# A change to a kernel

A Trainium2 kernel in raw Bass. Each change is traced through the code before it is run; then its result is given, and at the end why.

## The inputs

From the reference program:

~~~python
kernel_name = 'mk_sandwich_d1_jaxref_r8_dd99a0'
~~~

The reference program's inputs, by name, type and shape:

~~~text
L0_attn_hidden_states: float32 [16, 512, 128]
L0_attn_Wq: float32 [128, 1024]
L0_attn_Wk: float32 [128, 256]
L0_attn_Wv: float32 [128, 256]
L0_attn_Wo: float32 [1024, 128]
L0_attn_Wg1: float32 [128, 16]
L0_attn_Wg2: float32 [16, 256]
L0_attn_bg2: float32 [256]
L0_attn_g_norm_weight: float32 [64]
L0_ffn_router_w: float32 [8, 128]
L0_ffn_router_b: float32 [8]
L0_ffn_gate_w: float32 [8, 512, 128]
L0_ffn_up_w: float32 [8, 512, 128]
L0_ffn_down_w: float32 [8, 128, 512]
~~~

## The kernel

This version passes the check below. Parts that the changes do not touch are left out, as marked.

~~~python
from contextlib import ExitStack
import numpy as np
import concourse.bass as bass
from concourse import mybir
P = 128
F32 = mybir.dt.float32
U32 = mybir.dt.uint32
I32 = mybir.dt.int32
BF16 = mybir.dt.bfloat16
ALU = mybir.AluOpType
ACT = mybir.ActivationFunctionType
LOG_EXP = "natural_log_exp_and_others"
SILU = "silu_and_others"
AX = mybir.AxisListType.X
D = 64
C = 64
HID = 128
LOW = 16
PAIRS = 2
R = 4
E = 8
# ... lines 22 to 28 stand in the diff
C_IDENT, C_MASK, C_TRI, C_IOTA, C_SCAN = 0, 128, 192, 320, 328
C_EPS_HEAD, C_EPS_LN = C_SCAN + 1024, C_SCAN + 1025
C_BASE = C_SCAN + 1026
C_ONES = C_BASE + 8
# ... lines 33 to 42 stand in the diff
    NT = L // P
# ... lines 44 to 50 stand in the diff
            return ctx.enter_context(nc.sbuf_tensor(name, shape, dt))
        def ps(name, shape):
            return ctx.enter_context(nc.psum_tensor(name, shape, F32))
# ... lines 54 to 61 stand in the diff
        wv_sb = sb("wv_sb", [P, 2 * PAIRS * D])
        wo_sb = sb("wo_sb", [P, PAIRS * R, HID])
# ... lines 64 to 71 left out
        wgate_sb = sb("wgate_sb", [P, E, FF])
        wup_sb = sb("wup_sb", [P, E, FF])
        wdown_sb = sb("wdown_sb", [P, E, FB, HID])
        ident = cst[:, C_IDENT:C_IDENT + P]
# ... lines 76 to 81 stand in the diff
        zeros = sb("zeros", [P, PAD_ROWS, XW])
        xa = sb("xa", [P, NT, HID])
# ... lines 84 to 91 stand in the diff
        step_log = sb("step_log", [P, PAIRS, NC])
        step = sb("step", [P, PAIRS, NC])
        qT = sb("qT", [P, PAIRS, NC, R, C])
        kT = sb("kT", [P, PAIRS, NC, P])
# ... lines 96 to 98 left out
        S_mid = sb("S_mid", [P, NC, PAIRS, P])
# ... lines 100 to 104 left out
        last_rows = flat[:, 0:2 * NT * XW].rearrange("p (k t w) -> p k t w", k=2, t=NT)
        on = flat[:, 6 * PAIRS * L:6 * PAIRS * L + 8 * P].rearrange("p (b k v) -> p b k v", b=2, k=4)
# ... lines 107 to 112 left out
        x1 = sb("x1", [P, NT, HID])
        x1n = sb("x1n", [P, 2, NT, XW])
# ... lines 115 to 118 left out
        top_f = sb("top_f", [P, NT, 8])
# ... lines 120 to 124 left out
        rowf = sb("rowf", [P, 2, NT])
        rowi = sb("rowi", [P, 2, NT], U32)
        last_rowi = sb("last_rowi", [P, 2, NT], U32)
        diff = sb("diff", [P, NT])
        ediff = sb("ediff", [P, NT])
# ... lines 130 to 136 stand in the diff
        til = sb("til", [P, E])
# ... lines 138 to 171 stand in the diff
        merge_bank = [pW[:, 0:HID], pJ[0][:, 0:HID], pW[:, 0:HID], pW[:, 0:HID]]
        def query_turn(n):
# ... lines 174 to 179 left out
        tail_ready = sem("tail_ready")
        goal_ready = sem("goal_ready")
        copied = sem("copied")
# ... lines 183 to 197 stand in the diff
        const_made = sem("const_made")
        xa_in = sem("xa_in")
        xr_in = sem("xr_in")
        x1_out = sem("x1_out")
# ... lines 202 to 246 left out
        x1_ready = sem("x1_ready")
# ... lines 248 to 273 left out
        scattered = sem("scattered")
        dve_step = sem("dve_step")
        counts_ready = sem("counts_ready")
# ... lines 277 to 279 left out
        xt_in = sem("xt_in")
        xt_psum = sem("xt_psum")
        xt_ready = sem("xt_ready")
        up_psum = sem("up_psum")
        silu_ready = sem("silu_ready")
# ... lines 285 to 298 stand in the diff
        def at_start(j):
            return isinstance(j, int) and j == 0
# ... lines 301 to 307 stand in the diff
            return ap.to_broadcast(list(shape))
        WEIGHTS = [(wq_sb, wq), (wk_sb, wk), (wv_sb, wv), (wo_sb, wo), (wg1_sb, wg1), (wg2_sb, wg2),
                   (bg2_sb, bg2), (gn_sb, gnorm), (rw_sb, rw), (rb_sb, rb.to_broadcast([P, E])), (cst, consts)]
        BIG = [(wgate_sb, wgate), (wup_sb, wup), (wdown_sb, wdown)]
# ... lines 312 to 324 stand in the diff
                sp.dma_start(xr[:], seq(xv, i)).then_inc(xr_in, 16)
                if ahead:
                    sp.wait_ge(xn_ready, (i + 2) * NT)
                    settle(sp)
                    sp.dma_start(xa[:], seq(xv, i + 2)).then_inc(xa_in, 16)
                if last:
                    sp.dma_start(xs_dram[E * CAP:E * CAP + ROWS].rearrange("(p t) h -> p t h", p=P),
                                 zeros[:, 0:2, :]).then_inc(pad_out, 16)
                    sp.wait_ge(ends_ready, 1)
                    for e in range(E):
# ... lines 335 to 343 stand in the diff
            with sp.Fori(1, S - 2) as i:
# ... lines 345 to 395 stand in the diff
            def norm_transposes(j, routed=False):
# ... lines 397 to 399 left out
                for t in range(NT):
                    last = tr(pW[:, t * P:(t + 1) * P], xn[:, t, :], ident)
# ... lines 402 to 583 left out
            def rows_transposed(t):
                pe.wait_ge(xt_in, t * 16 + 16)
                for k in range(2):
                    last = tr(pT[:, k * P:(k + 1) * P], xt[:, k, 0:HID], ident)
# ... lines 588 to 590 left out
            bank = [pA[0][:].rearrange("p a c -> p (a c)"), pA[1][:].rearrange("p a c -> p (a c)"),
                    pJ[0][:], pJ[1][:]]
            ybank = [pO[0][:, 0, :], pO[1][:, 0, :]]
            ends = [pe.value_load(cum_i[0:1, e:e + 1], min_val=e + 1, max_val=TILES) for e in range(E)]
            rows_transposed(0)
            for e in range(E):
                with pe.Fori(0 if e == 0 else ends[e - 1], ends[e]) as t:
# ... lines 598 to 604 left out
                    pe.wait_ge(y_ready, FIRST + t * 2)
                    for f in range(FB):
                        pe.wait_ge(h_ready, FIRST + t * FB + f + 1)
                        for k in range(2):
# ... lines 609 to 640 stand in the diff
            def eps(col):
                return cst[:, col:col + 1]
            def norm_rstd(j):
                act.wait_ge(xn_stat, j * 2 * NT + 2 * NT)
                a(lnv[:, 0, :], mv[:, 0, :, 1], ACT.Ln, bias=eps(C_EPS_LN)).then_inc(xn_lnv, 1)
# ... lines 646 to 809 left out
            total = act.value_load(cum_i[0:1, E - 1:E], min_val=2 * T // ROWS, max_val=TILES)
            bank = [pA[0][:].rearrange("p a c -> p (a c)"), pA[1][:].rearrange("p a c -> p (a c)"),
# ... lines 812 to 814 left out
            a(xtT[:], pT[:, 0:ROWS], ACT.Copy).then_inc(xt_ready, 1)
            def tile(t):
                for f in range(FB):
                    act.wait_ge(up_psum, t * FB + f + 1)
                    act.wait_ge(h_ready, FIRST + t * FB)
                    a(sil[:, f, :], bank[f][:, 0:ROWS], ACT.Silu).then_inc(silu_ready, 1)
# ... lines 821 to 854 stand in the diff
            def norm_stats(j):
                dve.wait_ge(xa_in, j * 16 + 16)
                if not at_start(j):
# ... lines 858 to 949 left out
            def chunks(i, more, routed):
# ... lines 951 to 954 left out
                for c in range(NC):
# ... lines 956 to 959 left out
                        gate_scan(i + 1, (c - 3) // 2)
# ... lines 961 to 967 stand in the diff
                            weigh(i - 1, x1n[:])
# ... lines 969 to 983 left out
            def router_stats(i, tiles=WHOLE):
# ... lines 985 to 991 left out
                for t in tiles:
                    v.bn_aggr(mv[:, 2, t, :], st[:, 2, t, :]).then_inc(r_aggr, 1)
            def last_residual(t):
# ... lines 995 to 1001 stand in the diff
                dve.wait_ge(r_rstd, n + 1)
                for t in tiles:
                    v.tensor_scalar(last_rows[:, 0, t, 0:HID], x1[:, t, :], mv[:, 2, t, 0:1], rstd[:, 2, t:t + 1],
                                    ALU.subtract, ALU.mult).then_inc(x1n_ready, 1)
            def choose(i, n, tiles=WHOLE):
                part = slice(tiles[0], tiles[-1] + 1)
# ... lines 1008 to 1024 left out
                for k in range(2):
                    v.tensor_tensor(pick[:, k, part, :], wide(iota8.unsqueeze(1), P, m, E),
                                    wide(top_f[:, part, k:k + 1], P, m, E), ALU.is_equal).then_inc(pick_ready, 1)
                dve.wait_ge(pick_ready, n * 2 + 2)
# ... lines 1029 to 1036 stand in the diff
                v.tensor_scalar(den[:, part], ediff[:, part], 1.0, None, ALU.add).then_inc(den_ready, 1)
                dve.wait_ge(den_ready, n + 1)
# ... lines 1039 to 1054 stand in the diff
                dve.wait_ge(base_ready, FIRST + n)
                v.tensor_tensor(place[:, part, :],
                                pJ[1][:, tiles[0] * E:(tiles[-1] + 1) * E].rearrange("p (t e) -> p t e", e=E),
                                wide(base[:].unsqueeze(1), P, m, E), ALU.add).then_inc(place_ready, 1)
                dve.wait_ge(place_ready, n + 1)
                v.tensor_tensor(base[:], base[:], pJ[1][:, NT * E:(NT + 1) * E], ALU.add).then_inc(base_ready, 1)
                v.tensor_tensor(placed[:, :, part, :], pick[:, :, part, :],
                                wide(place[:, part, :].unsqueeze(1), P, 2, m, E), ALU.mult).then_inc(placed_ready, 1)
                dve.wait_ge(placed_ready, n + 1)
# ... lines 1064 to 1069 stand in the diff
            v.tensor_copy(base[:], cst[:, C_BASE:C_BASE + E]).then_inc(const_made, 1)
            v.tensor_copy(goal[:].rearrange("p k t -> p (k t)"), cst[:, C_GOAL:C_GOAL + 8]).then_inc(const_made, 1)
            v.memset(zeros[:], 0.0).then_inc(const_made, 1)
# ... lines 1073 to 1079 stand in the diff
            for p in range(PAIRS):
                gate_scan(0, p)
# ... lines 1082 to 1089 left out
            with dve.Fori(1, S - 1) as i:
                turn(i, True)
# ... lines 1092 to 1098 stand in the diff
            weigh(S - 1, last_rows, HALVES[0])
# ... lines 1100 to 1106 stand in the diff
                ins.then_inc(dve_step, 1)
                dve.wait_ge(dve_step, steps[0])
# ... lines 1109 to 1112 left out
            link(v.tensor_scalar(til_i[:], cnt_i[:], ROWS.bit_length() - 1, None, ALU.arith_shift_right))
            link(v.tensor_copy(til[:], til_i[:]))
# ... lines 1115 to 1169 stand in the diff
            def norm_apply(j):
# ... lines 1171 to 1210 left out
            def residual(i, t):
                pool.wait_ge(an_ready, i * NT + t + 1)
                settle(pool)
# ... lines 1214 to 1220 stand in the diff
                g.tensor_tensor(x1[:, t, :], an[:, t, :], xr[:, t, :], ALU.add).then_inc(x1_ready, 1)
            def copy_rows(i):
                pool.wait_ge(x1n_ready, FIRST + i * NT + NT)
                settle(pool)
                g.tensor_copy(x1n[:, 1, :, 0:HID], x1n[:, 0, :, 0:HID]).then_inc(copied, 1)
                pool.wait_ge(copied, i + 1)
                settle(pool)
            def scatter(i):
# ... lines 1229 to 1234 stand in the diff
                        g.indirect_dma_start(out=xs_dram, in_=x1n[:, k, t, :], in_offset=None,
                                             out_offset=bass.IndirectOffsetOnAxis(ap=rowi[:, k, t:t + 1], axis=0))\
                            .then_inc(scattered, 16)
            def scatter_last(n, tiles):
                pool.wait_ge(tail_ready, (S - 1 + n) * 2 + 2)
                settle(pool)
# ... lines 1241 to 1246 stand in the diff
                        g.indirect_dma_start(out=xs_dram, in_=last_rows[:, k, t, :], in_offset=None,
                                             out_offset=bass.IndirectOffsetOnAxis(ap=last_rowi[:, k, t:t + 1], axis=0))\
                            .then_inc(scattered, 16)
            def scattered_all(i):
                pool.wait_ge(scattered, (i + 1) * (16 * 2 * NT))
# ... lines 1252 to 1282 left out
            turn(S - 1, True, False)
# ... lines 1284 to 1329 stand in the diff
    g = {n.removeprefix("L0_"): np.asarray(a) for n, a in inputs.items()}
    x = np.ascontiguousarray(g["attn_hidden_states"])
    cap = x.shape[0] * x.shape[1] + ROWS
# ... lines 1333 to 1339 left out
    c[:, C_EPS_LN] = LN_EPS
    c[:, C_BASE:C_BASE + E] = np.arange(E) * cap
# ... lines 1342 to 1348 stand in the diff
        "wk": g["attn_Wk"].reshape(HID, PAIRS, P),
# ... lines 1350 to 1369 left out
~~~

## The check

Each version is built for the chip and then run in the instruction-level simulator with its race detector on. The run must end, and the outputs must be finite and agree with the reference within bounds. A version can fail by a data race, a semaphore race, a deadlock, NaN or inf, wrong values, a read of memory that it has not written, or a refusal by the build. The simulator fills memory that was never written with NaN and refuses most reads of bytes that still belong to an earlier tile.

## Change 1, to the kernel above

~~~diff
--- before.py
+++ after.py
@@ -22,7 +22,8 @@
 FF = 512
 FB = FF // P
 ROWS = 256
-XW = HID + 2
+GATE, PART, GOAL, X1 = HID, HID + 1, HID + 2, HID + 3
+XW = X1 + HID
 NORM_EPS = 1e-6
 LN_EPS = 1e-5
 GATE_NORMALIZER = 16.0
@@ -33,10 +34,10 @@
 C_GOAL = C_ONES + 8
 C_PAD = C_GOAL + 8
 PAD_ROWS = 6
-TJ = 8
-DEEP = 4
-ACT_TILES = 6
-C_END = C_PAD + PAD_ROWS
+TILES_MOST = 72
+NEWTON = 3
+C_TNUM = C_PAD + 2 * PAD_ROWS
+C_END = C_TNUM + TILES_MOST + 1
 def build(nc, x, wq, wk, wv, wo, wg1, wg2, bg2, gnorm, rw, rb, wgate, wup, wdown, consts, out):
     S, L, _ = x.shape
     NC = L // C
@@ -44,7 +45,7 @@
     T = S * L
     CAP = T + ROWS
     TILES = 2 * T // ROWS + E
-    TC = T // P // TJ
+    assert TILES == TILES_MOST
     ctx = ExitStack()
     with ctx:
         def sb(name, shape, dt=F32):
@@ -54,8 +55,7 @@
         def sem(name):
             return ctx.enter_context(nc.semaphore(name))
         xs_dram = nc.dram_tensor("expert_rows", (E * CAP + ROWS, XW), F32).ap()
-        ys_dram = nc.dram_tensor("expert_out", (2 * T + ROWS, HID), F32).ap()
-        x1_dram = nc.dram_tensor("after_attention", (T, HID), F32).ap()
+        ys_dram = nc.dram_tensor("expert_out", (E * CAP, HID), F32).ap()
         cst = sb("cst", [P, C_END])
         wq_sb = sb("wq_sb", [P, PAIRS, R, P])
         wk_sb = sb("wk_sb", [P, PAIRS, P])
@@ -76,6 +76,7 @@
         causal = cst[:, C_MASK:C_MASK + C]
         iota8 = cst[:, C_IOTA:C_IOTA + E]
         ones_row = cst[:, C_ONES:C_ONES + E]
+        tnum = cst[0:1, C_TNUM:C_TNUM + TILES + 1]
         in_chunk = cst[:, C_SCAN:C_SCAN + 1024]
         tri = sb("tri", [P, P], BF16)
         ones = sb("ones", [P, P], BF16)
@@ -84,8 +85,8 @@
         xr = sb("xr", [P, NT, HID])
         xn = sb("xn", [P, NT, HID])
         xnT = sb("xnT", [P, L])
-        arena = sb("arena", [P, TC, TJ, HID])
-        flat = arena[:].rearrange("p n j h -> p (n j h)")
+        arena = sb("arena", [P, 6 * PAIRS * L + 8 * P])
+        flat = arena[:]
         def gate_view(n):
             return flat[:, n * PAIRS * L:(n + 1) * PAIRS * L].rearrange("p (a l) -> p a l", a=PAIRS)
         absz, relz, run, rel, grow, shrink = (gate_view(n) for n in range(6))
@@ -130,7 +131,7 @@
         den = sb("den", [P, NT])
         gts = sb("gts", [P, 2, NT])
         goal = sb("goal", [P, 2, NT])
-        later = sb("later", [P, 2, NT])
+        early = sb("early", [P, 2, NT])
         cnt = sb("cnt", [P, E])
         cnt_i = sb("cnt_i", [P, E], I32)
         til_i = sb("til_i", [P, E], I32)
@@ -138,34 +139,37 @@
         cum = sb("cum", [P, E])
         cum_i = sb("cum_i", [P, E], U32)
         end_i = sb("end_i", [P, E], U32)
-        xt = sb("xt", [P, 2, XW])
+        tge = flat[0:1, 4096:4096 + (TILES + 1) * E].rearrange("p (t e) -> p t e", e=E)
+        tmul = flat[0:1, 5120:5120 + (TILES + 1) * E].rearrange("p (t e) -> p t e", e=E)
+        rest_i = sb("rest_i", [P, 1], U32)
+        te = sb("te", [1, TILES + 1])
+        tprev = sb("tprev", [1, TILES + 1])
+        trow = sb("trow", [1, TILES + 1])
+        trow_i = sb("trow_i", [1, TILES + 1], U32)
+        xt = sb("xt", [P, 2, GOAL])
         tail_next = sb("tail_next", [P, 2, 2])
         tail = sb("tail", [P, 2, 2])
         xtT = sb("xtT", [P, ROWS])
         y = sb("y", [P, 2, HID])
         sil = kJ[:].rearrange("p n a j -> p (n a j)")[:, 0:FB * ROWS].rearrange("p (f n) -> p f n", f=FB)
         hT = vJ[:].rearrange("p n a j -> p (n a j)")[:, 0:FB * ROWS].rearrange("p (f n) -> p f n", f=FB)
-        tst = sb("tst", [P, 2, TJ, 6])
-        tmv = sb("tmv", [P, DEEP, TJ, 2])
-        tln = sb("tln", [P, 2, TJ])
-        trs = sb("trs", [P, DEEP, TJ])
-        tmr = sb("tmr", [P, 2, TJ])
-        toff = sb("toff", [P, DEEP, TJ])
-        W = TJ * HID
-        def pieces(*homes):
-            return [home[:, k * W:(k + 1) * W] for home in homes for k in range(home.shape[1] // W)]
-        ya = pieces(qT[:].rearrange("p a n r c -> p (a n r c)"), kT[:].rearrange("p a n j -> p (a n j)"),
-                    S_mid[:].rearrange("p n a j -> p (n a j)"))
-        yb = pieces(wgate_sb[:].rearrange("p e f -> p (e f)"), wup_sb[:].rearrange("p e f -> p (e f)"))
+        partner = sb("partner", [P, 2, HID])
+        total_y = sb("total_y", [P, 2, HID])
+        done = sb("done", [P, 2, HID])
+        late = sb("late", [P, 2, XW - GOAL])
+        goal_i = sb("goal_i", [P, 2, 1], U32)
+        fst = sb("fst", [P, 2, 6])
+        fmv = sb("fmv", [P, 2, 2])
+        fve = sb("fve", [P, 2])
+        fvh = sb("fvh", [P, 2])
+        fbits = sb("fbits", [P, 2], I32)
+        fres = sb("fres", [P, 2, 2])
+        frs = sb("frs", [P, NEWTON + 1, 2])
         pA = [ps(f"pA{n}", [P, PAIRS, R * C]) for n in range(2)]
         pO = [ps(f"pO{n}", [P, 4, P]) for n in range(2)]
         pJ = [ps(f"pJ{n}", [P, 512]) for n in range(2)]
         pT = ps("pT", [P, 512])
         pW = ps("pW", [P, 512])
-        eight = [pA[0][:].rearrange("p a c -> p (a c)"), pA[1][:].rearrange("p a c -> p (a c)"), pJ[0][:], pJ[1][:],
-                 pW[:], pT[:], pO[0][:].rearrange("p k v -> p (k v)"), pO[1][:].rearrange("p k v -> p (k v)")]
-        def sum_of(n, j):
-            return eight[n % DEEP * 2 + j // NT][:, j % NT * HID:(j % NT + 1) * HID]
         four = [pA[0][:].rearrange("p a c -> p (a c)"), pA[1][:].rearrange("p a c -> p (a c)"), pJ[0][:], pJ[1][:]]
         key_bank = [pO[0][:].rearrange("p k v -> p (k v)"), pO[1][:].rearrange("p k v -> p (k v)"), pT[:]]
         key_bank.append(pJ[0][:])
@@ -183,15 +187,26 @@
         last_copied = sem("last_copied")
         tail_next_ready = sem("tail_next_ready")
         tail_kept = sem("tail_kept")
-        y_free = sem("y_free")
-        a_in = [sem(f"a_in{n}") for n in range(TC)]
-        b_in = [sem(f"b_in{n}") for n in range(TC)]
-        later_ready = sem("later_ready")
-        c_mr = sem("c_mr")
-        c_last = sem("c_last")
-        c_norm_v = sem("c_norm_v")
-        x1_back = sem("x1_back")
-        c_off = sem("c_off")
+        early_ready = sem("early_ready")
+        part_ready = sem("part_ready")
+        last_x1 = [sem(f"last_x1_{n}") for n in range(2)]
+        ys_zero = sem("ys_zero")
+        table_ready = sem("table_ready")
+        y_saved = sem("y_saved")
+        partner_zero = sem("partner_zero")
+        partner_in = sem("partner_in")
+        late_in = sem("late_in")
+        total_ready = sem("total_ready")
+        f_stat = sem("f_stat")
+        f_aggr = sem("f_aggr")
+        f_var = sem("f_var")
+        f_bits = sem("f_bits")
+        f_guess = sem("f_guess")
+        f_res = sem("f_res")
+        f_norm = sem("f_norm")
+        done_ready = sem("done_ready")
+        goal_kept = sem("goal_kept")
+        done_out = sem("done_out")
         settled = sem("settled")
         vJ_zero = sem("vJ_zero")
         weights_in = sem("weights_in")
@@ -285,14 +300,6 @@
         h_ready = sem("h_ready")
         y_psum = sem("y_psum")
         y_ready = sem("y_ready")
-        y_out = sem("y_out")
-        c_sum = sem("c_sum")
-        c_stat = sem("c_stat")
-        c_lnv = sem("c_lnv")
-        c_rstd = sem("c_rstd")
-        c_norm = sem("c_norm")
-        c_res = sem("c_res")
-        c_out = sem("c_out")
         FIRST = 1
         WHOLE = range(NT)
         HALVES = [range(0, NT // 2), range(NT // 2, NT)]
@@ -301,7 +308,8 @@
         def settle(eng):
             eng.sem_inc(settled, 1)
         xv = x.rearrange("s (t p) h -> s p t h", p=P)
-        x1v = x1_dram.rearrange("(s t p) h -> s p t h", p=P, t=NT)
+        ysv = ys_dram.rearrange("(s p a) h -> s p a h", s=S, p=P)
+        ov = out.rearrange("s l h -> (s l) h")
         def seq(v, i):
             return v[bass.ds(i, 1)].rearrange("a p t h -> p (a t) h")
         def wide(ap, *shape):
@@ -312,13 +320,20 @@
         @block.sync
         def _(sp):
             for credited in (x1_ready, x1nT_ready, base_ready, x1_out, x1n_ready, h_ready,
-                             y_ready, y_free, y_psum, xt_psum, tail_next_ready, tail_kept):
+                             y_ready, y_saved, y_psum, xt_psum, tail_next_ready, tail_kept,
+                             total_ready, done_ready):
                 sp.sem_inc(credited, FIRST)
             sp.dma_start(xa[:], seq(xv, 0)).then_inc(xa_in, 16)
             for dst, src in WEIGHTS:
                 sp.dma_start(dst[:], src).then_inc(weights_in, 16)
             for dst, src in BIG:
                 sp.dma_start(dst[:], src).then_inc(tail_in, 16)
+            def x1_to_rows(i, rows, tiles, landed):
+                part = slice(tiles[0], tiles[-1] + 1)
+                sp.wait_ge(x1_ready, FIRST + i * NT + tiles[-1] + 1)
+                settle(sp)
+                for k in range(2):
+                    sp.dma_start(rows[:, k, part, X1:XW], x1[:, part, :]).then_inc(landed, 16)
             def sequence(i, ahead, last=False):
                 sp.wait_ge(x1_ready, FIRST + i * NT)
                 settle(sp)
@@ -335,9 +350,19 @@
                         first = sp.value_load(end_i[0:1, e:e + 1], min_val=e * CAP, max_val=e * CAP + T - L)
                         sp.dma_start(xs_dram[bass.ds(first, PAD_ROWS * P)].rearrange("(p a) h -> p a h", p=P),
                                      zeros[:]).then_inc(pad_out, 16)
-                sp.wait_ge(x1_ready, FIRST + (i + 1) * NT)
-                settle(sp)
-                sp.dma_start(seq(x1v, i), x1[:]).then_inc(x1_out, 16)
+                if last:
+                    for n, tiles in enumerate(HALVES):
+                        x1_to_rows(i, last_rows, tiles, last_x1[n])
+                    return
+                if not at_start(i):
+                    sp.wait_ge(scattered, i * (16 * 2 * NT))
+                    settle(sp)
+                x1_to_rows(i, x1n, WHOLE, x1_out)
+                clear(i)
+            sp.wait_ge(const_made, 8)
+            zero_rows = zeros[:, 0:1, X1:XW].to_broadcast([P, E * CAP // (S * P), HID])
+            def clear(i):
+                sp.dma_start(seq(ysv, i), zero_rows).then_inc(ys_zero, 16)
             sp.wait_ge(xn_ready, NT)
             sp.dma_start(xa[:], seq(xv, 1)).then_inc(xa_in, 16)
             sequence(0, True)
@@ -345,51 +370,48 @@
                 sequence(i, True)
             sequence(S - 2, False)
             sequence(S - 1, False, True)
-            sp.wait_ge(counts_ready, 1)
-            ends = [sp.value_load(cum_i[0:1, e:e + 1], min_val=e + 1, max_val=TILES) for e in range(E)]
-            sp.wait_ge(scattered, 16 * 2 * NT * S)
+            clear(S - 1)
+            sp.wait_ge(counts_ready, 2)
+            rest = sp.value_load(rest_i[0:1, 0:1], min_val=E - 3, max_val=TILES - 3)
+            sp.wait_ge(table_ready, 1)
+            def first_of(t, most):
+                return sp.value_load(trow_i[0:1, bass.ds(t, 1)], min_val=0, max_val=most)
             def load_rows(first):
-                sp.dma_start(xt[:], xs_dram[bass.ds(first, ROWS)].rearrange("(t p) h -> p t h", p=P))\
+                sp.dma_start(xt[:], xs_dram[bass.ds(first, ROWS), 0:GOAL].rearrange("(t p) h -> p t h", p=P))\
                   .then_inc(xt_in, 16)
-            def load_tile(e, t):
+            def load_tile(t):
+                first = first_of(t, E * CAP)
                 sp.wait_ge(xt_psum, FIRST + t)
                 settle(sp)
                 sp.wait_ge(tail_next_ready, FIRST + t)
                 settle(sp)
-                if e == 0:
-                    load_rows(t * ROWS)
-                else:
-                    load_rows(nc.s_assert_within(
-                        (t - ends[e - 1]) * ROWS + e * CAP, min_val=e * CAP, max_val=(e + 1) * CAP - ROWS,
-                        skip_runtime_bounds_check_because="tile t of expert e lies in its own rows"))
-            for e in range(E):
-                with sp.Fori(0 if e == 0 else ends[e - 1], ends[e]) as t:
-                    load_tile(e, t)
-            total = ends[E - 1]
-            sp.wait_ge(xt_psum, FIRST + total)
+                load_rows(first)
+            def save(t, first):
+                sp.wait_ge(y_ready, FIRST + t * 2 + 2)
+                settle(sp)
+                sp.dma_start(ys_dram[bass.ds(first, ROWS)].rearrange("(t p) h -> p t h", p=P), y[:])\
+                  .then_inc(y_saved, 16)
+            def load_late(t, first):
+                sp.wait_ge(done_ready, FIRST + t)
+                settle(sp)
+                sp.dma_start(late[:], xs_dram[bass.ds(first, ROWS), GOAL:XW].rearrange("(t p) h -> p t h", p=P))\
+                  .then_inc(late_in, 16)
+            sp.wait_ge(ys_zero, 16 * S)
+            sp.wait_ge(scattered, 16 * 2 * NT * S)
+            load_tile(0)
+            load_tile(1)
+            with sp.Fori(0, rest + 2) as t:
+                load_tile(t + 2)
+                first = first_of(t, E * CAP - ROWS)
+                save(t, first)
+                load_late(t, first)
+            load_late(rest + 2, first_of(rest + 2, E * CAP - ROWS))
+            sp.wait_ge(xt_in, rest * 16 + 64)
             settle(sp)
-            sp.wait_ge(tail_next_ready, FIRST + total)
+            sp.wait_ge(late_in, rest * 16 + 48)
             settle(sp)
-            load_rows(E * CAP)
-            sp.wait_ge(xt_in, total * 16 + 16)
+            sp.wait_ge(done_out, rest * 32 + 96)
             settle(sp)
-            ysum = ys_dram[0:2 * T].rearrange("(k p n m) h -> k n p (m h)", k=2, p=P, m=TJ)
-            ob = out.rearrange("s l h -> (s l) h").rearrange("(p n m) h -> n p (m h)", p=P, m=TJ)
-            sp.wait_ge(y_out, ends[E - 2] * 32)
-            settle(sp)
-            for n in range(TC):
-                sp.dma_start(ya[n], ysum[0, n]).then_inc(a_in[n], 16)
-            sp.wait_ge(y_out, total * 32)
-            settle(sp)
-            for n in range(TC):
-                sp.dma_start(yb[n], ysum[1, n]).then_inc(b_in[n], 16)
-            for n in range(TC):
-                if n < TC - 1:
-                    sp.wait_ge(c_res, 2 * n + 2)
-                else:
-                    sp.wait_ge(c_last, 2)
-                sp.dma_start(ob[n], ya[n]).then_inc(c_out, 16)
-            sp.wait_ge(c_out, TC * 16)
         @block.tensor
         def _(pe):
             mm, tr = nc.tensor.matmul, nc.tensor.transpose
@@ -609,32 +631,6 @@
                             last = mm(ybank[k], hT[:, f, k * P:(k + 1) * P], wdown_sb[:, e, f, :],
                                       start=(f == 0), stop=(f == FB - 1))
                     last.then_inc(y_psum, 1)
-            halves = [slice(0, W // 2), slice(W // 2, W)]
-            def lower_experts(n):
-                pe.wait_ge(a_in[n], 16)
-                if n == 0:
-                    pe.wait_ge(h_ready, FIRST + ends[E - 1] * FB)
-                elif n == 2:
-                    pe.wait_ge(xt_ready, ends[E - 1] + 1)
-                elif n == 3:
-                    pe.wait_ge(y_ready, FIRST + ends[E - 1] * 2)
-                elif n >= DEEP:
-                    pe.wait_ge(c_norm, (n - DEEP + 1) * ACT_TILES)
-                    pe.wait_ge(c_norm_v, (n - DEEP + 1) * (TJ - ACT_TILES))
-                for half in range(2):
-                    mm(eight[n % DEEP * 2 + half], ident, ya[n][:, halves[half]], start=True, stop=False)
-            def upper_experts(n):
-                pe.wait_ge(b_in[n], 16)
-                for half in range(2):
-                    mm(eight[n % DEEP * 2 + half], ident, yb[n][:, halves[half]], start=False, stop=True)\
-                        .then_inc(c_sum, 1)
-            for n in range(DEEP):
-                lower_experts(n)
-            for n in range(DEEP):
-                upper_experts(n)
-            for n in range(DEEP, TC):
-                lower_experts(n)
-                upper_experts(n)
         @block.scalar
         def _(act):
             a = nc.scalar.activation
@@ -821,34 +817,13 @@
                 act.wait_ge(xt_psum, FIRST + t + 2)
                 a(xtT[:], pT[:, 0:ROWS], ACT.Copy).then_inc(xt_ready, 1)
                 act.wait_ge(y_psum, FIRST + t + 1)
-                act.wait_ge(y_free, FIRST + t)
+                act.wait_ge(y_saved, FIRST + t * 16)
+                act.wait_ge(total_ready, FIRST + t)
                 act.wait_ge(tail_kept, FIRST + t + 1)
                 for k in range(2):
                     a(y[:, k, :], pO[k][:, 0, :], ACT.Copy, scale=tail[:, k, 0:1]).then_inc(y_ready, 1)
-            x1b = x1_dram.rearrange("(p n j) h -> n p j h", p=P, j=TJ)
-            act.wait_ge(x1_out, FIRST + 16 * S)
-            for n in range(TC):
-                tile(n)
-                act.dma_start(arena[:, n, :, :], x1b[n]).then_inc(x1_back, 16)
-            with act.Fori(TC, total) as t:
+            with act.Fori(0, total) as t:
                 tile(t)
-            act.preload_act_table_set(LOG_EXP)
-            def row_rstd(n):
-                act.wait_ge(c_stat, (n + 1) * 2 * TJ)
-                a(tln[:, n % 2, :], tmv[:, n % DEEP, :, 1], ACT.Ln, bias=eps(C_EPS_LN)).then_inc(c_lnv, 1)
-                act.wait_ge(c_lnv, n + 1)
-                if n >= DEEP:
-                    act.wait_ge(c_norm_v, (n - DEEP + 1) * (TJ - ACT_TILES))
-                a(trs[:, n % DEEP, :], tln[:, n % 2, :], ACT.Exp, scale=-0.5).then_inc(c_rstd, 1)
-            row_rstd(0)
-            for n in range(TC):
-                if n + 1 < TC:
-                    row_rstd(n + 1)
-                act.wait_ge(c_off, n + 1)
-                for j in (*range(NT, ACT_TILES), *range(NT)):
-                    a(ya[n][:, j * HID:(j + 1) * HID], sum_of(n, j),
-                      ACT.Identity, scale=trs[:, n % DEEP, j:j + 1], bias=toff[:, n % DEEP, j:j + 1])\
-                        .then_inc(c_norm, 1)
         @block.vector
         def _(dve):
             v = nc.vector
@@ -961,7 +936,7 @@
                     if routed and c == 4:
                         choose(i - 1, i - 1)
                     if routed and c == 6:
-                        places(i - 1, rowi)
+                        places(i - 1, rowi, x1n[:])
                         if not more:
                             dve.wait_ge(base_ready, FIRST + i)
                             v.tensor_copy(end_i[:], base[:]).then_inc(ends_ready, 1)
@@ -995,7 +970,7 @@
                 dve.wait_ge(an_ready, (S - 1) * NT + t + 1)
                 dve.wait_ge(xr_in, (S - 1) * 16 + 16)
                 if t == 0:
-                    dve.wait_ge(x1_out, FIRST + (S - 1) * 16)
+                    dve.wait_ge(x1_out, FIRST + (S - 1) * 32)
                     dve.wait_ge(x1n_ready, FIRST + (S - 1) * NT)
                 v.tensor_tensor(x1[:, t, :], an[:, t, :], xr[:, t, :], ALU.add).then_inc(x1_ready, 1)
             def last_norm(n, tiles):
@@ -1029,8 +1004,8 @@
                 v.tensor_tensor(both[:, part, :], pick[:, 0, part, :], pick[:, 1, part, :], ALU.add)\
                     .then_inc(both_ready, 1)
                 for k in range(2):
-                    v.tensor_tensor(later[:, k, part], top_f[:, part, k], top_f[:, part, 1 - k], ALU.is_gt)\
-                        .then_inc(later_ready, 1)
+                    v.tensor_tensor(early[:, k, part], top_f[:, part, k], top_f[:, part, 1 - k], ALU.is_lt)\
+                        .then_inc(early_ready, 1)
             def weigh(n, rows, tiles=WHOLE):
                 part = slice(tiles[0], tiles[-1] + 1)
                 dve.wait_ge(ediff_ready, n + 1)
@@ -1039,16 +1014,16 @@
                 v.reciprocal(gts[:, 0, part], den[:, part]).then_inc(g1_ready, 1)
                 dve.wait_ge(g1_ready, n + 1)
                 v.tensor_tensor(gts[:, 1, part], gts[:, 0, part], ediff[:, part], ALU.mult).then_inc(g2_ready, 1)
-                dve.wait_ge(later_ready, n * 2 + 2)
-                v.scalar_tensor_tensor(out=rows.bitcast(U32)[:, :, part, HID + 1], in0=later[:, :, part],
+                dve.wait_ge(early_ready, n * 2 + 2)
+                v.scalar_tensor_tensor(out=rows.bitcast(U32)[:, :, part, GOAL], in0=early[:, :, part],
                                        scalar=float(T), in1=goal[:, :, part], op0=ALU.mult, op1=ALU.add)\
                     .then_inc(tail_ready, 1)
                 dve.wait_ge(g2_ready, n + 1)
-                v.tensor_copy(rows[:, :, part, HID], gts[:, :, part]).then_inc(tail_ready, 1)
+                v.tensor_copy(rows[:, :, part, GATE], gts[:, :, part]).then_inc(tail_ready, 1)
             def next_goals(n):
                 dve.wait_ge(tail_ready, n * 2 + 2)
                 v.tensor_scalar(goal[:], goal[:], float(L), None, ALU.add).then_inc(goal_ready, 1)
-            def places(n, rows_at, tiles=WHOLE):
+            def places(n, rows_at, rows, tiles=WHOLE):
                 part = slice(tiles[0], tiles[-1] + 1)
                 m = len(tiles)
                 dve.wait_ge(rank_psum, n + 1)
@@ -1064,6 +1039,11 @@
                 v.tensor_reduce(rowf[:, :, part], placed[:, :, part, :], AX, ALU.add).then_inc(rowf_ready, 1)
                 dve.wait_ge(rowf_ready, n + 1)
                 v.tensor_copy(rows_at[:, :, part], rowf[:, :, part]).then_inc(rowi_ready, 1)
+                dve.wait_ge(early_ready, n * 2 + 2)
+                for k in range(2):
+                    v.scalar_tensor_tensor(out=rows.bitcast(U32)[:, k, part, PART], in0=early[:, k, part],
+                                           scalar=float(E * CAP), in1=rowf[:, 1 - k, part],
+                                           op0=ALU.mult, op1=ALU.add).then_inc(part_ready, 1)
             dve.wait_ge(weights_in, 16 * len(WEIGHTS))
             v.tensor_copy(tri[:], cst[:, C_TRI:C_TRI + P]).then_inc(const_made, 1)
             v.memset(ones[:], 1.0).then_inc(const_made, 1)
@@ -1073,7 +1053,8 @@
             v.memset(kT[:], 0.0).then_inc(const_made, 1)
             v.tensor_scalar(nbg2_sb[:], bg2_sb[:], -1.0, None, ALU.mult).then_inc(const_made, 1)
             dve.wait_ge(const_made, 7)
-            v.tensor_copy(zeros[:].bitcast(U32)[:, :, HID + 1], cst[:, C_PAD:C_PAD + PAD_ROWS]).then_inc(const_made, 1)
+            v.tensor_copy(zeros[:].bitcast(U32)[:, :, PART:GOAL + 1],
+                          cst[:, C_PAD:C_PAD + 2 * PAD_ROWS].rearrange("p (a k) -> p a k", k=2)).then_inc(const_made, 1)
             norm_stats(0)
             dve.wait_ge(w12_psum, 1)
             v.tensor_copy(w12_sb[:].rearrange("k p j -> k (p j)"), pT[:, 0:PAIRS * P]).then_inc(w12_ready, 1)
@@ -1092,7 +1073,7 @@
             chunks(S - 1, False, True)
             choose(S - 1, S - 1, HALVES[0])
             merged_stats(S - 1, NT - 1)
-            places(S - 1, last_rowi, HALVES[0])
+            places(S - 1, last_rowi, last_rows, HALVES[0])
             merged_apply(S - 1, NT - 1)
             last_residual(NT - 1)
             router_stats(S - 1, HALVES[1])
@@ -1100,7 +1081,7 @@
             last_norm(S, HALVES[1])
             choose(S - 1, S, HALVES[1])
             weigh(S, last_rows, HALVES[1])
-            places(S, last_rowi, HALVES[1])
+            places(S, last_rowi, last_rows, HALVES[1])
             steps = [0]
             def link(ins):
                 steps[0] += 1
@@ -1115,55 +1096,145 @@
             link(v.tensor_scalar(til[:], til[:], 1.0, None, ALU.max))
             link(v.tensor_tensor_scan(cum[:], ones_row, til[:], 0.0, ALU.mult, ALU.add))
             v.tensor_copy(cum_i[:], cum[:]).then_inc(counts_ready, 1)
-            dve.wait_ge(counts_ready, 1)
+            v.tensor_scalar(rest_i[:], cum[:, E - 1:E], -3.0, None, ALU.add).then_inc(counts_ready, 1)
+            dve.wait_ge(counts_ready, 2)
+            n1 = TILES + 1
+            link(v.tensor_tensor(tge, wide(tnum.unsqueeze(2), 1, n1, E), wide(cum[0:1, :].unsqueeze(1), 1, n1, E),
+                                 ALU.is_ge))
+            link(v.tensor_tensor(tmul, tge, wide(til[0:1, :].unsqueeze(1), 1, n1, E), ALU.mult))
+            link(v.tensor_reduce(te[:], tge, AX, ALU.add))
+            link(v.tensor_reduce(tprev[:], tmul, AX, ALU.add))
+            link(v.tensor_tensor(trow[:], tnum, tprev[:], ALU.subtract))
+            link(v.tensor_scalar(trow[:], trow[:], float(ROWS), None, ALU.mult))
+            link(v.scalar_tensor_tensor(out=trow[:], in0=te[:], scalar=float(CAP), in1=trow[:],
+                                        op0=ALU.mult, op1=ALU.add))
+            link(v.tensor_scalar(trow[:], trow[:], float(E * CAP), None, ALU.min))
+            v.tensor_copy(trow_i[:], trow[:]).then_inc(table_ready, 1)
             dve.wait_ge(xt_in, 16)
-            v.tensor_copy(tail_next[:].bitcast(U32), xt[:, :, HID:XW].bitcast(U32)).then_inc(tail_next_ready, 1)
-            total = dve.value_load(cum_i[0:1, E - 1:E], min_val=E, max_val=TILES)
+            v.tensor_copy(tail_next[:].bitcast(U32), xt[:, :, GATE:GOAL].bitcast(U32)).then_inc(tail_next_ready, 1)
+            rest = dve.value_load(rest_i[0:1, 0:1], min_val=E - 3, max_val=TILES - 3)
             bank = [pA[0][:].rearrange("p a c -> p (a c)"), pA[1][:].rearrange("p a c -> p (a c)"),
                     pJ[0][:], pJ[1][:]]
-            with dve.Fori(0, total) as t:
-                for f in range(FB):
-                    dve.wait_ge(silu_ready, t * FB + f + 1)
-                    if f == 0:
-                        dve.wait_ge(y_psum, FIRST + t)
-                    v.tensor_tensor(hT[:, f, :], bank[f][:, ROWS:2 * ROWS], sil[:, f, :], ALU.mult)\
-                        .then_inc(h_ready, 1)
-                dve.wait_ge(y_free, FIRST + t)
+            def multiply(t, f):
+                dve.wait_ge(silu_ready, t * FB + f + 1)
+                if f == 0:
+                    dve.wait_ge(y_psum, FIRST + t)
+                v.tensor_tensor(hT[:, f, :], bank[f][:, ROWS:2 * ROWS], sil[:, f, :], ALU.mult)\
+                    .then_inc(h_ready, 1)
+            def keep_tail(t):
+                if not at_start(t):
+                    dve.wait_ge(partner_in, t * 32)
+                dve.wait_ge(y_ready, FIRST + t * 2)
                 dve.wait_ge(tail_next_ready, FIRST + t + 1)
                 v.tensor_copy(tail[:].bitcast(U32), tail_next[:].bitcast(U32)).then_inc(tail_kept, 1)
+            def next_tail(t):
                 dve.wait_ge(tail_kept, FIRST + t + 1)
                 dve.wait_ge(xt_in, t * 16 + 32)
-                v.tensor_copy(tail_next[:].bitcast(U32), xt[:, :, HID:XW].bitcast(U32)).then_inc(tail_next_ready, 1)
-            def row_stats(n):
-                for half in range(2):
-                    dve.wait_ge(c_sum, 2 * n + half + 1)
-                    for j in range(half * NT, half * NT + NT):
-                        v.bn_stats(tst[:, n % 2, j, :], sum_of(n, j)).then_inc(c_stat, 1)
-                dve.wait_ge(c_stat, n * 2 * TJ + TJ)
-                if n >= DEEP:
-                    dve.wait_ge(c_off, n - DEEP + 1)
-                for j in range(TJ):
-                    v.bn_aggr(tmv[:, n % DEEP, j, :], tst[:, n % 2, j, :]).then_inc(c_stat, 1)
-            def normalise(n):
-                dve.wait_ge(c_rstd, n + 1)
-                dve.wait_ge(c_norm, n * ACT_TILES + ACT_TILES - NT)
-                for j in range(ACT_TILES, TJ):
-                    v.tensor_scalar(ya[n][:, j * HID:(j + 1) * HID], sum_of(n, j), tmv[:, n % DEEP, j, 0:1],
-                                    trs[:, n % DEEP, j:j + 1], ALU.subtract, ALU.mult).then_inc(c_norm_v, 1)
-            row_stats(0)
-            row_stats(1)
-            for n in range(TC):
-                if n + 2 < TC:
-                    row_stats(n + 2)
-                normalise(n)
-            n = TC - 1
-            dve.wait_ge(x1_back, 16 * TC)
-            rest = arena[:, n, :, :].rearrange("p j h -> p (j h)")
-            for half in (1, 0):
-                cols = slice(half * W // 2, half * W // 2 + W // 2)
-                dve.wait_ge(c_norm, n * ACT_TILES + (ACT_TILES - NT if half else ACT_TILES))
-                dve.wait_ge(c_norm_v, (n + 1) * (TJ - ACT_TILES))
-                v.tensor_tensor(ya[n][:, cols], ya[n][:, cols], rest[:, cols], ALU.add).then_inc(c_last, 1)
+                v.tensor_copy(tail_next[:].bitcast(U32), xt[:, :, GATE:GOAL].bitcast(U32)).then_inc(tail_next_ready, 1)
+            def add_partner(t):
+                dve.wait_ge(y_ready, FIRST + t * 2 + 2)
+                dve.wait_ge(partner_in, t * 32 + 32)
+                if not at_start(t):
+                    dve.wait_ge(f_norm, t * 2)
+                v.tensor_tensor(total_y[:], y[:], partner[:], ALU.add).then_inc(total_ready, 1)
+            def row_stats(t):
+                dve.wait_ge(total_ready, FIRST + t + 1)
+                settle(dve)
+                for k in range(2):
+                    v.bn_stats(fst[:, k, :], total_y[:, k, :]).then_inc(f_stat, 1)
+            def row_aggr(t):
+                dve.wait_ge(f_stat, t * 2 + 2)
+                settle(dve)
+                for k in range(2):
+                    v.bn_aggr(fmv[:, k, :], fst[:, k, :]).then_inc(f_aggr, 1)
+            def half_var(t):
+                dve.wait_ge(f_aggr, t * 2 + 2)
+                v.tensor_scalar(fve[:], fmv[:, :, 1], LN_EPS, None, ALU.add).then_inc(f_var, 1)
+                v.tensor_scalar(fvh[:], fmv[:, :, 1], LN_EPS, -0.5, ALU.add, ALU.mult).then_inc(f_var, 1)
+            def halve_bits(t):
+                dve.wait_ge(f_var, t * 2 + 1)
+                v.tensor_scalar(fbits[:], fve[:].bitcast(I32), 1, None, ALU.arith_shift_right).then_inc(f_bits, 1)
+            def first_guess(t):
+                dve.wait_ge(f_bits, t + 1)
+                v.tensor_scalar(frs[:, 0, :].bitcast(I32), fbits[:], -1.0, float(0x5F3759DF), ALU.mult, ALU.add)\
+                    .then_inc(f_guess, 1)
+            def residue(t, r):
+                dve.wait_ge(f_guess, t * (NEWTON + 1) + r + 1)
+                if r == 0:
+                    dve.wait_ge(f_var, t * 2 + 2)
+                for k in range(2):
+                    v.scalar_tensor_tensor(out=fres[:, r % 2, k:k + 1], in0=fvh[:, k:k + 1],
+                                           scalar=frs[:, r, k:k + 1], in1=frs[:, r, k:k + 1],
+                                           op0=ALU.mult, op1=ALU.mult).then_inc(f_res, 1)
+            def better_guess(t, r):
+                dve.wait_ge(f_res, (t * NEWTON + r) * 2 + 2)
+                v.scalar_tensor_tensor(out=frs[:, r + 1, :], in0=fres[:, r % 2, :], scalar=1.5, in1=frs[:, r, :],
+                                       op0=ALU.add, op1=ALU.mult).then_inc(f_guess, 1)
+            def normalise(t):
+                dve.wait_ge(f_guess, (t + 1) * (NEWTON + 1))
+                if not at_start(t):
+                    dve.wait_ge(done_out, t * 32)
+                for k in range(2):
+                    v.tensor_scalar(done[:, k, :], total_y[:, k, :], fmv[:, k, 0:1], frs[:, NEWTON, k:k + 1],
+                                    ALU.subtract, ALU.mult).then_inc(f_norm, 1)
+            def keep_goal(t):
+                dve.wait_ge(late_in, t * 16 + 16)
+                v.tensor_copy(goal_i[:], late[:, :, 0:1].bitcast(U32)).then_inc(goal_kept, 1)
+            def add_x1(t):
+                dve.wait_ge(f_norm, t * 2 + 2)
+                v.tensor_tensor(done[:], done[:], late[:, :, 1:1 + HID], ALU.add).then_inc(done_ready, 1)
+            def tile(t, m, n):
+                multiply(t, 0)
+                if n is not None:
+                    half_var(n)
+                    halve_bits(n)
+                multiply(t, 1)
+                if n is not None:
+                    first_guess(n)
+                    residue(n, 0)
+                multiply(t, 2)
+                if n is not None:
+                    better_guess(n, 0)
+                    residue(n, 1)
+                multiply(t, 3)
+                if n is not None:
+                    better_guess(n, 1)
+                keep_tail(t)
+                if n is not None:
+                    residue(n, 2)
+                next_tail(t)
+                if n is not None:
+                    better_guess(n, 2)
+                    normalise(n)
+                    keep_goal(n)
+                if m is not None:
+                    add_partner(m)
+                if n is not None:
+                    add_x1(n)
+                if m is not None:
+                    row_stats(m)
+                    row_aggr(m)
+            def finish(t):
+                half_var(t)
+                halve_bits(t)
+                first_guess(t)
+                for r in range(NEWTON):
+                    residue(t, r)
+                    better_guess(t, r)
+                normalise(t)
+                keep_goal(t)
+            tile(0, None, None)
+            tile(1, 0, None)
+            tile(2, 1, 0)
+            with dve.Fori(0, rest) as n:
+                tile(n + 3, n + 2, n + 1)
+            finish(rest + 1)
+            add_partner(rest + 2)
+            add_x1(rest + 1)
+            row_stats(rest + 2)
+            row_aggr(rest + 2)
+            finish(rest + 2)
+            add_x1(rest + 2)
         @block.gpsimd
         def _(pool):
             g = nc.gpsimd
@@ -1214,7 +1285,7 @@
                 pool.wait_ge(xr_in, i * 16 + 16)
                 settle(pool)
                 if t == 0:
-                    pool.wait_ge(x1_out, FIRST + i * 16)
+                    pool.wait_ge(x1_out, FIRST + i * 32)
                     settle(pool)
                     pool.wait_ge(x1n_ready, FIRST + i * NT)
                     settle(pool)
@@ -1229,6 +1300,10 @@
                 pool.wait_ge(tail_ready, i * 2 + 2)
                 settle(pool)
                 pool.wait_ge(rowi_ready, i + 1)
+                settle(pool)
+                pool.wait_ge(part_ready, i * 2 + 2)
+                settle(pool)
+                pool.wait_ge(x1_out, FIRST + i * 32 + 32)
                 settle(pool)
                 for t in range(NT):
                     for k in range(2):
@@ -1241,6 +1316,10 @@
                 pool.wait_ge(last_copied, n + 1)
                 settle(pool)
                 pool.wait_ge(rowi_ready, S + n)
+                settle(pool)
+                pool.wait_ge(part_ready, (S - 1 + n) * 2 + 2)
+                settle(pool)
+                pool.wait_ge(last_x1[n], 32)
                 settle(pool)
                 for t in tiles:
                     for k in range(2):
@@ -1284,46 +1363,44 @@
             pool.wait_ge(pad_out, 16 * (E + 1))
             for n, tiles in enumerate(HALVES):
                 scatter_last(n, tiles)
-            pool.wait_ge(counts_ready, 1)
-            total = pool.value_load(cum_i[0:1, E - 1:E], min_val=E, max_val=TILES)
-            with pool.Fori(0, total) as t:
-                pool.wait_ge(y_ready, FIRST + t * 2 + 2)
+            g.memset(partner[:], 0.0).then_inc(partner_zero, 1)
+            pool.wait_ge(ys_zero, 16 * S)
+            settle(pool)
+            pool.wait_ge(partner_zero, 1)
+            settle(pool)
+            pool.wait_ge(counts_ready, 2)
+            rest = pool.value_load(rest_i[0:1, 0:1], min_val=E - 3, max_val=TILES - 3)
+            def gather(t):
+                pool.wait_ge(tail_kept, FIRST + t + 1)
+                settle(pool)
+                pool.wait_ge(total_ready, FIRST + t)
+                settle(pool)
+                pool.wait_ge(y_saved, FIRST + t * 16)
                 settle(pool)
                 for k in range(2):
                     g.indirect_dma_start(
-                        out=ys_dram, in_=y[:, k, :], in_offset=None,
-                        out_offset=bass.IndirectOffsetOnAxis(ap=tail[:, k, 1:2].bitcast(U32), axis=0))\
-                        .then_inc(y_out, 16)
-                pool.wait_ge(y_out, t * 32 + 32)
-                pool.sem_inc(y_free, 1)
-            def offsets(n):
-                pool.wait_ge(c_rstd, n + 1)
-                settle(pool)
-                if n >= DEEP:
-                    pool.wait_ge(c_norm, (n - DEEP + 1) * ACT_TILES)
-                    settle(pool)
-                g.tensor_tensor(tmr[:, n % 2, :], tmv[:, n % DEEP, :, 0], trs[:, n % DEEP, :], ALU.mult)\
-                    .then_inc(c_mr, 1)
-                pool.wait_ge(c_mr, n + 1)
-                settle(pool)
-                g.tensor_scalar(toff[:, n % DEEP, :], tmr[:, n % 2, :], -1.0, None, ALU.mult).then_inc(c_off, 1)
-            def residuals(n):
-                for half in (1, 0):
-                    cols = slice(half * W // 2, half * W // 2 + W // 2)
-                    pool.wait_ge(c_norm, n * ACT_TILES + (ACT_TILES - NT if half else ACT_TILES))
-                    settle(pool)
-                    if half == 1:
-                        pool.wait_ge(c_norm_v, (n + 1) * (TJ - ACT_TILES))
-                        settle(pool)
-                    g.tensor_tensor(ya[n][:, cols], ya[n][:, cols],
-                                    arena[:, n, :, :].rearrange("p j h -> p (j h)")[:, cols], ALU.add)\
-                        .then_inc(c_res, 1)
-            pool.wait_ge(x1_back, 16 * TC)
-            settle(pool)
-            offsets(0)
-            for n in range(TC - 1):
-                offsets(n + 1)
-                residuals(n)
+                        out=partner[:, k, :], in_=ys_dram, out_offset=None,
+                        in_offset=bass.IndirectOffsetOnAxis(ap=tail[:, k, 1:2].bitcast(U32), axis=0),
+                        bounds_check=E * CAP - 1, oob_is_err=False).then_inc(partner_in, 16)
+            def hand_out(t):
+                pool.wait_ge(done_ready, FIRST + t + 1)
+                settle(pool)
+                pool.wait_ge(goal_kept, t + 1)
+                settle(pool)
+                for k in range(2):
+                    g.indirect_dma_start(
+                        out=ov, in_=done[:, k, :], in_offset=None,
+                        out_offset=bass.IndirectOffsetOnAxis(ap=goal_i[:, k, :], axis=0),
+                        bounds_check=T - 1, oob_is_err=False).then_inc(done_out, 16)
+            gather(0)
+            gather(1)
+            gather(2)
+            hand_out(0)
+            with pool.Fori(0, rest) as n:
+                gather(n + 3)
+                hand_out(n + 1)
+            hand_out(rest + 1)
+            hand_out(rest + 2)
 def kernel(**inputs):
     import concourse.bacc as _bacc
     from concourse.bass_utils import run_bass_kernel_spmd as _run
@@ -1342,7 +1419,8 @@
     c[:, C_ONES:C_ONES + E] = 1
     tokens = x.shape[0] * x.shape[1]
     c[:, C_GOAL:C_GOAL + 8] = np.arange(P)[:, None] + np.tile(np.arange(4) * P, 2)
-    c[:, C_PAD:C_PAD + PAD_ROWS] = 2 * tokens + np.arange(P * PAD_ROWS).reshape(P, PAD_ROWS) % ROWS
+    c[:, C_PAD:C_PAD + 2 * PAD_ROWS] = np.tile([E * cap, tokens], PAD_ROWS)
+    c[:, C_TNUM:] = np.arange(TILES_MOST + 1)
     arrays = {
         "x": x,
         "wq": g["attn_Wq"].reshape(HID, PAIRS, 2, R, D).transpose(0, 1, 3, 2, 4).reshape(HID, PAIRS, R, P),
~~~

### Trace

1. Hunks in order.
   - Constants: row width `XW` goes from 130 to 259 (GATE 128, PART 129, GOAL 130, X1 131..258). The `TJ`/`DEEP` constants go; `C_TNUM` and `TILES_MOST` come.
   - DRAM: `ys_dram` becomes `(E*CAP, HID)`; `x1_dram` goes.
   - SBUF: `arena` becomes 7168 floats. `tge`/`tmul` are views of it. `partner`, `total_y`, `done`, `late`, `goal_i` and the `f*` buffers are new.
   - Semaphores: about 31 go and about 23 come.
   - SP: x1 goes into the row buffers, `ys_dram` is cleared, tiles are loaded by table, and `save` and `load_late` are new.
   - PE and ACT: the final combining phase goes.
   - DVE: `early`, PART, the tile table, and a pipelined sum, norm and residual.
   - Pool: `gather` and `hand_out` replace the scatter to `ys_dram`.

2. Sizes. `TILES = 2T/256 + 8 = 72` gives T = 8192. With NT = 4, L = 512 and S = 16, so CAP = 8448 and E*CAP = 67584. `ysv` has 67584/(16·128) = 33 rows per partition, which `E * CAP // (S * P)` matches. Zeros, x1n and the new buffers add about 12 KiB; arena and the old buffers return about 5. The total cannot be formed from the printed lines.

3. Arena views. `last_rows` is now 2·4·259 = 2072 floats, covering gate views 0 and 1 and 24 columns of view 2 (`run`); it was 1040. Could a gate view still be live when the last sequence writes there? `x1_to_rows` waits for `x1_ready` of the last sequence, which is downstream of its chunks. The readers of `relz` and `run` are left out, so this stays a small open risk. `tge` at 4096..4679 and `tmul` at 5120..5703 lie beyond 2072 and below 6144, and are written only after all routing.

4. Row construction. `x1_out` now gets 32 per sequence. The waits are `FIRST + i * 32` before x1 is overwritten, and `FIRST + i * 32 + 32` before scatter i. Both demand full counts. Can the copy overwrite x1n under a scatter in flight? `sp.wait_ge(scattered, i * (16 * 2 * NT))` covers sequences 0..i-1. Does that deadlock? Scatter i-1 needs `x1_out` through i-1, already issued by SP, and `routed` places it in turn i. No cycle appears. The last halves use separate `last_x1[n]`, each waited at 32.

5. PART and GOAL. `places` waits `early_ready` n·2+2 and has `rowf_ready` behind it. An early row gets partner + 67584, out of bounds; a late row gets its partner's row. Early rows get goal + 8192, also out of bounds. Pads carry 67584 and 8192, both out. Largest integer: about 135168, exact in the fp32 ALU by the Trainium skill's VectorE page (below 2^24). Top-2 experts differ, so exactly one row of each token is written out.

6. Does an out-of-bounds gather leave stale data? Yes, `partner` keeps an earlier tile's row, or the memset zeros. Those rows have GOAL out of bounds, so `hand_out` drops them, and the garbage is finite. Pad rows have variance 0, but `LN_EPS` keeps the root finite.

7. Tile table. At tile t, `te` counts experts with cum ≤ t and `tprev` sums their tiles, so `trow = (t - tprev)*256 + te*CAP`. At t = total, te = 8 and the cap gives 67584, whose zero rows are in `xs_dram`. Largest index: rest ≤ 69, t = rest+1 = 70, t+2 = 72, inside 73. Each step is linked by `dve_step`, and SP waits `table_ready`. `counts_ready` 2 covers `rest_i`.

8. `const_made`: tri, ones, base, goal, zeros, kT, nbg2 and pad columns make 8, so SP's wait is met before clearing. Clears are 15 in sequences plus `clear(S - 1)`, making 16·S. SP and Pool both wait for it.

9. Tile loop, first trips. DVE `tile(0)`: `keep_tail(0)` skips `partner_in`, needs `y_ready` 1 (credit) and `tail_next_ready` 2 (copied before the loop). `next_tail(0)` needs `xt_in` 32, from `load_tile(1)`. SP trip 0 loads tile 2, then saves 0, then loads late 0 on credit. `tile(1,0,None)`: `keep_tail(1)` needs `partner_in` 32, from `gather(0)` (tail_kept 2, total_ready 1, y_saved 1), and `y_ready` 3. `tile(2,1,0)`: `keep_goal(0)` needs `late_in` 16, already possible. No cycle.

10. Middle trip t. ACT's `xt_psum` FIRST+t+2 needs `load_tile(t+1)`, in SP trip t-1. That follows `load_late(t-2)`, which needs `add_x1(t-3)` in DVE `tile(t-1)`. That tile needs y(t-2) and `gather(t-2)`, both from earlier trips. `normalise(t-2)` needs `hand_out(t-3)`, which Pool issues after `gather(t-1)`; that needs only save(t-2) and `add_partner(t-2)`. Closed.

11. Last trips. The loop ends with `tile(rest+2, rest+1, rest)`. `finish(rest+1)` needs `done_out` (rest+1)·32, which is `hand_out(rest)`, the last in Pool's loop. `gather(rest+2)` needs save(rest+1), the last SP trip. Final counts: `xt_in` rest·16+64 is total+1 loads, `late_in` rest·16+48 is total, `done_out` rest·32+96 is 32·total. All match.

12. Buffer reuse. y: ACT waits `y_saved` FIRST+t·16 and `total_ready` FIRST+t. tail: `partner_in` t·32 and `y_ready` FIRST+2t. partner: `total_ready` FIRST+t. total_y: `f_norm` 2t. done and goal_i: `done_out` 32t, waited before `keep_goal`. late: `done_ready` FIRST+t, on the DVE op after `keep_goal`; the Trainium skill says VectorE's queue is strict FIFO, and the increment is on the later op.

13. DRAM order. `gather(t)` wants rows of lower experts, in tiles before t; `y_saved` FIRST+t·16 means tiles 0..t-1 landed. Can `save(t)` race with `gather(t)`? Nothing orders the two, but the gathered rows are never rows of tile t: lower expert rows or dropped indices. If the detector counted the whole `ys_dram` as read this would be reported. The passing code issues pad writes after `ends_ready`, with no printed wait for the running scatters into `xs_dram`, which suggests real rows are compared, though it does not settle it.

14. Newton. `fbits` near 5e8 rounds in fp32 by at most 16, and the guess by about 64 in 1e9; harmless for a seed. `fres = -0.5·v·r²`, then `(fres+1.5)·r`; error goes 3.4e-2, 2e-3, 5e-6, fp32 level. Counts: `f_guess` 4 per tile, `f_res` 6 per tile, matching the waits. The shift is on raw int32, as for `til_i`.

15. Operands. Pool touches only SBUF and DRAM. Indices are uint32 `[P,1]`. The new DVE inputs start at partition 0. HWDGE moves no cast and no transpose. Clearing is about 128·33/16 = 264 descriptors per engine, far below 65,535.

16. Weighing: no fault is certain. The riskiest new access is the gather from `ys_dram` beside running saves, closed by `pool.wait_ge(y_saved, FIRST + t * 16)` together with disjoint rows. Lesser risks are a detector that takes the whole tensor, and the wider `last_rows` over left-out gate readers. The forecast is a pass.

Verdict before the run: it passes the check (chance of passing: 75 in 100).

### Result

The version passed the check.

## Why change 1 passed

A near version failed with a semaphore race:

~~~text
SemaphoreRace: Pool (I-4212) waits for semaphore $131 x1_out >= 513, which can be met by SP (I-270) (incremented it to 497), SP (I-271) (incremented it to 513) and also by SP (I-274) (incremented it to 529), SP (I-275) (incremented it to 545): on hardware the wait may pass after either.
~~~

From that version to this one (the hunks that bear on the fault; 13 others are left out):

~~~diff
--- before.py
+++ after.py
@@ -189,4 +190,5 @@
         early_ready = sem("early_ready")
         part_ready = sem("part_ready")
+        last_x1 = [sem(f"last_x1_{n}") for n in range(2)]
         ys_zero = sem("ys_zero")
         table_ready = sem("table_ready")
@@ -327,10 +329,10 @@
             for dst, src in BIG:
                 sp.dma_start(dst[:], src).then_inc(tail_in, 16)
-            def x1_to_rows(i, rows, tiles):
+            def x1_to_rows(i, rows, tiles, landed):
                 part = slice(tiles[0], tiles[-1] + 1)
                 sp.wait_ge(x1_ready, FIRST + i * NT + tiles[-1] + 1)
                 settle(sp)
                 for k in range(2):
-                    sp.dma_start(rows[:, k, part, X1:XW], x1[:, part, :]).then_inc(x1_out, 16)
+                    sp.dma_start(rows[:, k, part, X1:XW], x1[:, part, :]).then_inc(landed, 16)
             def sequence(i, ahead, last=False):
                 sp.wait_ge(x1_ready, FIRST + i * NT)
@@ -350,11 +352,11 @@
                                      zeros[:]).then_inc(pad_out, 16)
                 if last:
-                    for tiles in HALVES:
-                        x1_to_rows(i, last_rows, tiles)
+                    for n, tiles in enumerate(HALVES):
+                        x1_to_rows(i, last_rows, tiles, last_x1[n])
                     return
                 if not at_start(i):
                     sp.wait_ge(scattered, i * (16 * 2 * NT))
                     settle(sp)
-                x1_to_rows(i, x1n, WHOLE)
+                x1_to_rows(i, x1n, WHOLE, x1_out)
                 clear(i)
             sp.wait_ge(const_made, 8)
@@ -1308,5 +1320,5 @@
                 pool.wait_ge(part_ready, (S - 1 + n) * 2 + 2)
                 settle(pool)
-                pool.wait_ge(x1_out, FIRST + (S - 1 + n) * 32 + 32)
+                pool.wait_ge(last_x1[n], 32)
                 settle(pool)
                 for t in tiles:
~~~

The easiest place to break is the last sequence, where `x1` goes into `last_rows` in two halves, two DMAs each, and `scatter_last(n, tiles)` may read a half only once both its DMAs have landed. Now `x1_to_rows(i, last_rows, tiles, last_x1[n])` gives each half its own semaphore, and Pool's `pool.wait_ge(last_x1[n], 32)` needs the full 16 from both.

The near version put all four on `x1_out`. With S = 16, sequences 0 to 14 bring it to 1 + 15·32 = 481. Half 0 takes it to 497 and 513 (I-270, I-271), half 1 to 529 and 545 (I-274, I-275). Pool's wait for 513 (I-4212) is `FIRST + (S - 1 + n) * 32 + 32` with n = 0. Nothing makes half 1's DMAs wait for half 0's, so increments from half 1 can fill that count while half 0 is still landing.

The rule comes from the message: a wait must not be one that two different sets of increments can meet; the Trainium skill's DMA page advises one semaphore per in-flight slot. On a chip the shared count could let stale rows be scattered; not run.

Earlier sequences may share `x1_out`, because `sp.wait_ge(scattered, i * (16 * 2 * NT))` holds the next pair until scatter i-1, which waited on `x1_out`, is done.

The trace in hindsight. The forecast was right. Step 4 decided it: it quoted the `scattered` wait and the separate `last_x1[n]`, though it did not say why the halves need separate counts, and step 16 ranked the gather as riskiest instead.

Three statements are false. Step 1, "about 23 come": 21 semaphores come, `last_x1` counting two. Step 10, "that needs only save(t-2) and add_partner(t-2)": `gather(t-1)` also waits `tail_kept` FIRST+t, from `keep_tail(t-1)`; that runs in tile t-1, so no cycle follows. Step 6, "Pad rows have variance 0": a pad row's gather is dropped, so its sum is a zero `y` plus whatever `partner` holds, which step 6 itself says may be an earlier tile's row; its variance is 0 only while the memset zeros remain, and `LN_EPS` keeps the root finite either way.

The pass settles, for the simulator, step 13's doubt about whole-tensor accounting and step 3's about the wider `last_rows`. Step 3 rested on left-out gate readers; step 13's inference from the pad writes was a guess.

To carry over. When a change makes several DMAs count on one semaphore, check for each wait whether a later DMA may be in flight before the waited ones have landed; if nothing holds it back, give the two separate semaphores, hold the later one back, or wait for the total of both.
